# A change to a kernel

A Trainium2 kernel in Tile for eight cores. Each change is traced through the code before it is run; then its result is given, and at the end why.

## The inputs

From the reference program:

~~~python
kernel_name = 'mk_macaron_d1_jaxref_r8_4dd77e'
~~~

The reference program's inputs, by name, type and shape, before any split over the cores:

~~~text
L0_attn_x: bfloat16 [8, 512, 128]
L0_attn_w_q: bfloat16 [128, 128]
L0_attn_w_k: bfloat16 [128, 128]
L0_attn_w_v: bfloat16 [128, 128]
L0_attn_w_o: bfloat16 [128, 128]
L0_attn_rel_emb: bfloat16 [65, 8]
L0_ffn_Wg: bfloat16 [8, 128, 512]
L0_ffn_Wu: bfloat16 [8, 128, 512]
L0_ffn_Wd: bfloat16 [8, 512, 128]
~~~

## The kernel

This version passes the check below.

~~~python
import numpy as np
import ml_dtypes
import concourse.bass as bass
from concourse import mybir
ACT = mybir.ActivationFunctionType
ALU = mybir.AluOpType
BF = mybir.dt.bfloat16
F32 = mybir.dt.float32
I32 = mybir.dt.int32
L, C, H, D, E, F = 512, 128, 16, 8, 8, 512
NB = L // 128
HL = L // 2
def input_shard_spec():
    return {"L0_attn_x": (("core_a", "core_b", "hbm"), None, None)}
def _bf(a):
    return np.ascontiguousarray(a).astype(ml_dtypes.bfloat16)
def _consts():
    p = np.arange(128)
    d, j4, c4, h16 = p % 8, (p // 8) % 4, p // 32, p // 8
    inv = 1.0 / 10000.0 ** (np.arange(0, D, 2) / D)
    iv = inv[d // 2]
    angk = np.arange(L)[None, :] * iv[:, None]
    trigk = np.stack([np.cos(angk), np.sin(angk)], 1)
    qc = np.arange(128)
    pos = 16 * (qc // 4)[None, :] + 4 * c4[:, None] + (qc % 4)[None, :]
    angq = pos * iv[:, None]
    trigq = np.stack([np.cos(angq), np.sin(angq)], 1)
    trig = np.concatenate([trigq.reshape(128, 256), trigk.reshape(128, 1024)], 1)
    m4 = (j4[:, None] == np.arange(4)[None, :]) * 1.0
    sel = np.zeros((128, 4, 32))
    for c in range(4):
        for q in range(4):
            for dd in range(8):
                sel[32 * c + 8 * q + dd, c, dd] = 1.0
    p36 = np.zeros((128, 128))
    for i in range(4):
        for dd in range(8):
            p36[32 * i + dd, 8 * i + dd] = 1.0
        p36[32 * i + 8, 32 + i] = 1.0
    k, cc, bb, q4 = np.ogrid[0:128, 0:4, 0:8, 0:4]
    caus = (16 * bb + 4 * cc + q4 >= k) * 1.0
    a1 = np.zeros((128, 64))
    for j in range(32):
        a1[32 - j, j] += 1.0
        a1[0, j] -= 1.0
        a1[j + 1, 32 + j] += 1.0
        a1[0, 32 + j] -= 1.0
    same_d = d[:, None] == d[None, :]
    repk = np.stack([same_d & (h16[:, None] == (4 * g + j4)[None, :]) for g in range(4)], 1) * 1.0
    repq = np.stack([same_d & (c4[:, None] == c4[None, :]) & (j4[:, None] == j) for j in range(4)], 1) * 1.0
    cb = np.concatenate([sel.reshape(128, 128), p36, a1, repk.reshape(128, 512), repq.reshape(128, 512), caus.reshape(128, 128)], 1)
    return _bf(np.eye(128)), _bf(cb), m4.astype(np.float32), trig.astype(np.float32)
def kernel(tc, ins, outs):
    nc = tc.nc
    PE, DVE, SC, GP, SP = nc.tensor, nc.vector, nc.scalar, nc.gpsimd, nc.sync
    id_np, cb_np, cf_np, trig_np = _consts()
    id_d = nc.inline_tensor(id_np, name="cst_id")
    cb_d = nc.inline_tensor(cb_np, name="cst_bf")
    cf_d = nc.inline_tensor(cf_np, name="cst_f32")
    trig_d = nc.inline_tensor(trig_np, name="cst_trig")
    x_d = ins["L0_attn_x"]
    out_d = outs[0]
    WR = 272
    d_r = nc.dram_tensor("scr_r", [128 * WR], BF)
    d_t = nc.dram_tensor("scr_t", [128 * 1280], BF)
    d_j = nc.dram_tensor("scr_j", [256], BF)
    with tc.sbuf_pool(name="cst", bufs=1) as cst, tc.sbuf_pool(name="wrk", bufs=1) as wrk, tc.sbuf_pool(name="rot", bufs=3) as rot, tc.psum_pool(name="ps", bufs=1) as ps:
        x0 = cst.tile([128, NB, C], BF, name="x0")
        ident = cst.tile([128, 128], BF, name="ident")
        wg = cst.tile([128, E, F], BF, name="wg")
        wu = cst.tile([128, E, F], BF, name="wu")
        wd = cst.tile([128, E, 4, C], BF, name="wd")
        cb = cst.tile([128, cb_np.shape[1]], BF, name="cb")
        m4 = cst.tile([128, 4], F32, name="m4")
        trig = cst.tile([128, 1280], F32, name="trig")
        wqkvo = cst.tile([128, 4, C], BF, name="wqkvo")
        rel = cst.tile([33, D], BF, name="rel")
        rel0 = cst.tile([128, D], BF, name="rel0")
        zero = cst.tile([128, 1280], BF, name="zero")
        mhalf = cst.tile([128, 2], F32, name="mhalf")
        junk = cst.tile([128, 2], F32, name="junk")
        GP.memset(mhalf[:], -0.5)
        GP.memset(junk[:], 1.0)
        GP.tensor_tensor(junk[:, 0:1], junk[:, 0:1], mhalf[:, 0:1], ALU.pow)
        for hf in range(2):
            SP.dma_start(out=x0[:, 2 * hf:2 * hf + 2], in_=x_d[0, hf * HL:(hf + 1) * HL].rearrange("(p s) c -> p s c", s=2))
        SC.dma_start(out=ident[:], in_=id_d[:, :])
        def ld(eng, t, nm, e0, e1):
            if nm == "Wd":
                eng.dma_start(out=t[:, e0:e1], in_=ins["L0_ffn_Wd"][e0:e1].rearrange("e (j p) c -> p e j c", p=128))
            else:
                eng.dma_start(out=t[:, e0:e1], in_=ins["L0_ffn_" + nm][e0:e1].rearrange("e p f -> p e f"))
        ld(SP, wg, "Wg", 0, 1)
        ld(SC, wu, "Wu", 0, 1)
        ld(SP, wd, "Wd", 0, 1)
        ld(SC, wu, "Wu", 1, 2)
        for e0, e1 in ((1, 2), (2, 4), (4, 6), (6, 8)):
            ld(SP, wg, "Wg", e0, e1)
            if e0 > 1:
                ld(SP, wu, "Wu", e0, e1)
            ld(SP, wd, "Wd", e0, e1)
            if e0 == 2:
                SP.dma_start(out=rel[:], in_=ins["L0_attn_rel_emb"][0:33, :])
                SP.dma_start(out=cb[:], in_=cb_d[:, :])
                for i, n in enumerate("qkvo"):
                    SP.dma_start(out=wqkvo[:, i, :], in_=ins[f"L0_attn_w_{n}"][:, :])
        SP.dma_start(out=m4[:], in_=cf_d[:, :])
        SP.dma_start(out=rel0[:], in_=ins["L0_attn_rel_emb"][0:1, :].to_broadcast([128, D]))
        SP.dma_start(out=trig[:], in_=trig_d[:, :])
        sel = cb[:, 0:128].rearrange("p (c r) -> p c r", c=4)
        p36, a1 = cb[:, 128:164], cb[:, 256:320]
        repk = cb[:, 320:832].rearrange("p (g m) -> p g m", g=4)
        repq = cb[:, 832:1344].rearrange("p (g m) -> p g m", g=4)
        caus = cb[:, 1344:1472].rearrange("p (c q) -> p c q", c=4)
        trigq = trig[:, 0:256].rearrange("p (t q) -> p t q", t=2)
        trigk = trig[:, 256:1280].rearrange("p (t l) -> p t l", t=2)
        wT = cst.tile([128, 6, C], BF, name="wT")
        rw = cst.tile([128, WR], BF, name="rw")
        tw = cst.tile([128, 1280], BF, name="tw")
        vs = cst.tile([128, NB, H, 32], BF, name="vs")
        warm = cst.tile([128, 8], F32, name="warm")
        DVE.memset(warm[:], 0.0)
        SC.activation(warm[:], warm[:], ACT.Silu)
        def s_tile(nm):
            return ps.tile([128, 2, 512], F32, name=nm, tag="s", bufs=3)
        def y_tile(nm, tag, shape=(128, 512)):
            return ps.tile(list(shape), F32, name=nm, tag=tag, bufs=1)
        def ln_stats(xs, hf, nm):
            st = wrk.tile([128, 2, 6], F32, name=f"st{nm}")
            mv = wrk.tile([128, 2, 2], F32, name=f"mv{nm}")
            hv = wrk.tile([128, 2], F32, name=f"hv{nm}")
            rs = wrk.tile([128, 2], F32, name=f"rs{nm}")
            xh = wrk.tile([128, 2, C], BF, name=f"xh{nm}")
            for b in range(2):
                DVE.bn_stats(out=st[:, b], in_=xs[:, 2 * hf + b])
            for b in range(2):
                DVE.bn_aggr(out=mv[:, b], in_=st[:, b])
            DVE.tensor_scalar(hv[:], mv[:, :, 1], 1e-5, None, ALU.add)
            GP.tensor_tensor(rs[:], hv[:], mhalf[:], ALU.pow)
            for b in range(2):
                DVE.tensor_scalar(xh[:, b], xs[:, 2 * hf + b], mv[:, b, 0:1], rs[:, b:b + 1], ALU.subtract, ALU.mult)
            return xh
        def ln_transpose(xh, tp, xT, token_order):
            for b in range(2):
                PE.transpose(tp[:, b * 128:(b + 1) * 128], xh[:, b], ident[:])
            if token_order:
                DVE.tensor_copy(xT.rearrange("c (p s) -> c s p", s=2), tp[:, 0:HL].rearrange("c (s p) -> c s p", s=2))
            else:
                DVE.tensor_copy(xT, tp[:, 0:HL])
        chains = []
        def tick():
            for g in list(chains):
                if next(g, "end") == "end":
                    chains.remove(g)
        def drain():
            while chains:
                tick()
        def ffn_stream(xT, y, nm):
            pend = []
            started = [False, False]
            left = [E * 4 * 2] * 2
            def down(depth):
                if len(pend) <= depth:
                    return
                h, e, js, hs = pend.pop(0)
                for jj, j in enumerate(js):
                    for hi, hf in enumerate(hs):
                        for b in range(2):
                            left[hf] -= 1
                            col = (jj * len(hs) + hi) * HL + b * 128
                            PE.matmul(y[hf][:, b * 128:(b + 1) * 128], lhsT=h[:, col:col + 128], rhs=wd[:, e, j], start=not started[hf], stop=left[hf] < 2, skip_group_check=True)
                            started[hf] = True
            def step(e, js, hs, alt=False):
                p = s_tile("p" + nm)
                for w, t in ((wg, 0), (wu, 1)):
                    for jj, j in enumerate(js):
                        n = len(hs) * HL
                        PE.matmul(p[:, t, jj * n:(jj + 1) * n], lhsT=w[:, e, j * 128:(j + 1) * 128], rhs=xT[:, hs[0] * HL:hs[0] * HL + n], start=jj == 0, stop=True, skip_group_check=True)
                s = rot.tile([128, 512], BF, name="s" + nm, tag="fs")
                h = rot.tile([128, 512], BF, name="h" + nm, tag="fh", bufs=5)
                SC.activation(s[:], p[:, 0], ACT.Silu)
                if alt:
                    u = rot.tile([128, 512], BF, name="u" + nm, tag="fu")
                    SC.copy(out=u[:], in_=p[:, 1])
                    GP.tensor_tensor(h[:], u[:], s[:], ALU.mult)
                else:
                    DVE.tensor_tensor(h[:], p[:, 1], s[:], ALU.mult)
                pend.append((h, e, js, hs))
                down(2)
            def flush():
                while pend:
                    down(0)
            return step, flush
        def prep_weights():
            wps = ps.tile([128, 4, C], BF, name="wps", tag="s", bufs=3)
            for i in range(4):
                PE.transpose(wps[:, i], wqkvo[:, i], ident[:])
            DVE.tensor_scalar(wT[:, 0], wps[:, 0], float(D) ** -0.5, None, ALU.mult)
            DVE.tensor_copy(wT[:, 2], wps[:, 1])
            DVE.tensor_copy(wT[:, 4:6], wps[:, 2:4])
            yield
            for k in (0, 2):
                src = wT[:, k].rearrange("p (a t) -> p a t", t=2)
                dst = wT[:, k + 1].rearrange("p (a t) -> p a t", t=2)
                GP.tensor_scalar(dst[:, :, 0], src[:, :, 1], -1.0, None, ALU.mult)
                GP.tensor_copy(dst[:, :, 1], src[:, :, 0])
            GP.memset(zero[:], 0.0)
            SP.dma_start(out=d_r[:].rearrange("(p f) -> p f", p=128), in_=zero[:, 0:WR])
            SP.dma_start(out=d_t[:].rearrange("(p f) -> p f", p=128), in_=zero[:])
            GP.memset(vs[:], 0.0)
            GP.memset(vs[:, :, :, D:D + 1], 1.0)
            yield
            relrep = wrk.tile([33, 16, D], BF, name="relrep")
            GP.tensor_copy(relrep[:], rel[:].unsqueeze(1).to_broadcast([33, 16, D]))
            pr = s_tile("pr")
            PE.matmul(pr[:, 0, 0:32], lhsT=relrep[:].rearrange("p a b -> p (a b)"), rhs=a1[0:33, 32:64], start=True, stop=True)
            PE.matmul(pr[0:32, 1, 0:D], lhsT=a1[0:33, 0:32], rhs=rel[:], start=True, stop=True)
            xr = wrk.tile([128, 32], BF, name="xr")
            DVE.tensor_copy(xr[:], pr[:, 0, 0:32])
            xj = wrk.tile([32, D], BF, name="xj")
            DVE.tensor_copy(xj[:], pr[0:32, 1, 0:D])
            SP.dma_start(out=d_j[:].rearrange("(j d) -> j d", d=D), in_=xj[:])
            SP.dma_start(out=bass.AP(d_r, 113, [[8 * WR + 1, 16], [WR, 8], [1, 32]]), in_=xr[:])
            SP.dma_start(out=bass.AP(d_t, 0, [[1288, 128], [1, 256]]), in_=bass.AP(d_j, 0, [[0, 128], [1, 256]]))
            SP.dma_start(out=rw[:], in_=d_r[:].rearrange("(p f) -> p f", p=128))
            SP.dma_start(out=tw[:], in_=d_t[:].rearrange("(p f) -> p f", p=128))
            yield
        qbd = [cst.tile([128, 4, 4, 64], BF, name=f"qbd{i}") for i in range(2)]
        qb4 = [cst.tile([128, 4, 4, 64], BF, name=f"qb4{i}") for i in range(2)]
        ktr = cst.tile([128, 4, L], BF, name="ktr")
        x1 = cst.tile([128, NB, C], F32, name="x1")
        x2 = cst.tile([128, NB, C], F32, name="x2")
        xTa = [cst.tile([128, HL], BF, name=f"xTa{i}") for i in range(2)]
        xTc = cst.tile([128, L], BF, name="xTc")
        def prep_attn(hf, tpb, pvb):
            t0 = hf * HL
            xh = ln_stats(x1, hf, f"n{hf}")
            for _ in range(3 - hf):
                yield
            ln_transpose(xh, tpb(), xTa[hf][:], True)
            yield
            xT = xTa[hf]
            xc = xT[:].rearrange("p (n c q) -> p c n q", c=4, q=4)
            pq = s_tile("pq")
            for t in range(2):
                for g in range(4):
                    for c in range(4):
                        PE.matmul(pq[32 * c:32 * c + 32, 0, (t * 4 + g) * 64:(t * 4 + g + 1) * 64], lhsT=wT[:, t, 32 * g:32 * g + 32], rhs=xc[:, c], start=t == 0 and g == 0, stop=True, skip_group_check=True)
            for t in range(2):
                PE.matmul(pq[:, 1, t * HL:(t + 1) * HL], lhsT=wT[:, 2 + t], rhs=xT[:], start=t == 0, stop=True, skip_group_check=True)
            tq = rot.tile([128, 2, 4, 64], F32, name="tq", tag="tk", bufs=2)
            for t in range(2):
                DVE.tensor_tensor(tq[:, t], pq[:, 0, t * 256:(t + 1) * 256].rearrange("p (g q) -> p g q", g=4), trigq[:, t, hf * 64:hf * 64 + 64].unsqueeze(1).to_broadcast([128, 4, 64]), ALU.mult)
            qc = rot.tile([128, 4, 64], BF, name="qc", tag="qc", bufs=2)
            DVE.tensor_tensor(qc[:], tq[:, 0], tq[:, 1], ALU.add)
            for j in range(4):
                DVE.tensor_scalar(qbd[hf][:, j], qc[:], m4[:, j:j + 1], None, ALU.mult)
            tk = rot.tile([128, 2, HL], F32, name="tk", tag="tk", bufs=2)
            DVE.tensor_tensor(tk[:], pq[:, 1].rearrange("p (t l) -> p t l", t=2), trigk[:, :, t0:t0 + HL], ALU.mult)
            kT = rot.tile([128, HL], BF, name="kT", tag="kT", bufs=2)
            DVE.tensor_tensor(kT[:], tk[:, 0], tk[:, 1], ALU.add)
            yield
            pb = s_tile("pb")
            for j in range(4):
                PE.matmul(pb[:, j // 2, (j % 2) * 256:(j % 2 + 1) * 256], lhsT=repq[:, j], rhs=qc[:].rearrange("p g q -> p (g q)"), start=j % 2 == 0, stop=True, skip_group_check=True)
            DVE.tensor_tensor(
                qb4[hf][:].rearrange("p j g (n q) -> p (j g n) q", q=4),
                pb[:].rearrange("p a (m q) -> p (a m) q", q=4),
                m4[:].unsqueeze(1).to_broadcast([128, 256, 4]),
                ALU.mult,
            )
            yield
            pk = s_tile("pk")
            for g in range(4):
                PE.matmul(pk[:, g // 2, (g % 2) * HL:(g % 2 + 1) * HL], lhsT=repk[:, g], rhs=kT[:], start=g % 2 == 0, stop=True, skip_group_check=True)
            SC.copy(out=ktr[:, :, t0:t0 + HL], in_=pk[:].rearrange("p a (g l) -> p (a g) l", g=2))
            yield
            pv = pvb()
            for b in range(2):
                PE.matmul(pv[:, b * 128:(b + 1) * 128], lhsT=xT[:, b * 128:(b + 1) * 128], rhs=wT[:, 4], start=b == 0, stop=True, skip_group_check=True)
            for b in range(2):
                DVE.tensor_tensor(vs[:, 2 * hf + b, :, 0:D], pv[:, b * 128:(b + 1) * 128].rearrange("p (h d) -> p h d", d=D), rel0[:].unsqueeze(1).to_broadcast([128, H, D]), ALU.add)
            yield
        def block_cols(qb, kb):
            return range(8) if kb == qb else (range(2) if kb == qb - 1 else ())
        def scores(qb, kb):
            hf, w = qb // 2, (qb % 2) * 32
            bs = block_cols(qb, kb)
            pt = rot.tile([128, 4, H, 32], BF, name="pt", tag="pt", bufs=4)
            St = [s_tile("S"), s_tile("S")]
            Sv = [St[c // 2][:, c % 2].rearrange("p (g j q) -> p g j q", g=4, j=4) for c in range(4)]
            for g in range(4):
                for c in range(4):
                    r = slice(32 * c, 32 * c + 32)
                    PE.matmul(Sv[c][:, g], lhsT=ktr[r, g, kb * 128:kb * 128 + 128], rhs=qbd[hf][r, :, g, w:w + 32], start=g == 0, stop=g == 3 and not bs, skip_group_check=True)
            for b in bs:
                c0 = (144 if kb == qb else 16) - 16 * b
                for c in range(4):
                    r = slice(32 * c, 32 * c + 32)
                    PE.matmul(Sv[c][:, :, :, 4 * b:4 * b + 4], lhsT=rw[r, c0:c0 + 128], rhs=qb4[hf][r, :, :, w + 4 * b:w + 4 * b + 4].rearrange("p j g q -> p g j q"), start=False, stop=b == bs[-1], skip_group_check=True)
            for pr in range(2):
                pc = pt[:, 2 * pr:2 * pr + 2]
                SC.activation(pc.rearrange("p c h q -> p c (h q)"), St[pr][:], ACT.Exp)
                if kb == qb:
                    (GP, DVE)[pr].tensor_tensor(pc, pc, caus[:, 2 * pr:2 * pr + 2].unsqueeze(2).to_broadcast([128, 2, H, 32]), ALU.mult)
            return pt
        class Query:
            def __init__(self, qb):
                self.qb = qb
                self.ctx = y_tile("ctx", "c", (128, 4, 128))
                self.rb = y_tile("rb", "r", (128, 8, H, 4))
                self.rstart = [True] * 4
            def accumulate(self, kb, pt):
                qb, ctx, rb = self.qb, self.ctx, self.rb
                bs = block_cols(qb, kb)
                for g in range(4):
                    for i in range(4):
                        h = 4 * g + i
                        PE.matmul(ctx[32 * i:32 * i + 32, g].rearrange("p (b c q) -> p c b q", c=4, q=4), lhsT=vs[:, kb, h], rhs=pt[:, :, h].rearrange("p c (b q) -> p c b q", q=4), start=kb == 0 and g == 0, stop=False, skip_group_check=True)
                for m in range(len(bs) * 4):
                    b, c = m // 4, m % 4
                    t0 = (4 * m + (0 if kb == qb else 128)) * D
                    PE.matmul(rb[32 * c:32 * c + 32, b], lhsT=tw[:, t0:t0 + 32], rhs=pt[:, c, :, 4 * b:4 * b + 4], start=self.rstart[c], stop=kb == qb, skip_group_check=True)
                    self.rstart[c] = False
            def finish(self):
                qb, ctx, rb = self.qb, self.ctx, self.rb
                mm = rot.tile([128, 8, H, 4], BF, name="mm", tag="mm", bufs=2)
                DVE.tensor_tensor(mm[:].rearrange("p b h q -> p (b h) q"), rb[:].rearrange("p b h q -> p (b h) q"), m4[:].unsqueeze(1).to_broadcast([128, 128, 4]), ALU.mult)
                yield
                for c in range(4):
                    for i in range(4):
                        PE.matmul(
                            ctx[32 * i:32 * i + 32].rearrange("p g (b c q) -> p g b c q", c=4, q=4)[:, :, :, c, :],
                            lhsT=sel[:, c],
                            rhs=mm[:].rearrange("p b (g i) q -> p i g b q", i=4)[:, i],
                            start=False, stop=c == 3, skip_group_check=True,
                        )
                cs = rot.tile([128, 512], BF, name="cs", tag="cs", bufs=2)
                DVE.tensor_copy(cs[:], ctx[:].rearrange("p g q -> p (g q)"))
                yield
                la = s_tile("la")
                lv = la[:, 0, 0:144].rearrange("p (g m) -> p g m", g=4)
                for g in range(4):
                    PE.matmul(lv[:, g], lhsT=cs[:, 128 * g:128 * g + 128], rhs=p36, start=g == 0, stop=True, skip_group_check=True)
                rl = rot.tile([128, 4, 4], F32, name="rl", tag="rl", bufs=2)
                DVE.reciprocal(rl[:], lv[:, :, 32:36])
                cn = rot.tile([128, H, D], BF, name="cn", tag="cn", bufs=2)
                DVE.tensor_tensor(cn[:].rearrange("p (g i) d -> p g i d", g=4), lv[:, :, 0:32].rearrange("p g (i d) -> p g i d", i=4), rl[:].unsqueeze(3).to_broadcast([128, 4, 4, D]), ALU.mult)
                yield
                lt = la[:, 0, 256:320].bitcast(BF)
                PE.transpose(lt, cn[:].rearrange("p h d -> p (h d)"), ident[:])
                ct = rot.tile([128, 128], BF, name="ct", tag="ct", bufs=2)
                DVE.tensor_copy(ct[:].rearrange("p (s j) -> p j s", s=2), lt.rearrange("p (j s) -> p j s", s=2))
                yield
                r, hf = slice(64 * (qb % 2), 64 * (qb % 2) + 64), qb // 2
                for s2 in range(2):
                    PE.matmul(la[r, 1, s2 * C:(s2 + 1) * C], lhsT=ct[:, 64 * s2:64 * s2 + 64], rhs=wT[:, 5], start=s2 == 0, stop=True, skip_group_check=True)
                DVE.tensor_tensor(x2[r, 2 * hf:2 * hf + 2].rearrange("p s c -> p (s c)"), la[r, 1, 0:2 * C], x1[r, 2 * hf:2 * hf + 2].rearrange("p s c -> p (s c)"), ALU.add)
                if qb % 2:
                    xh = ln_stats(x2, hf, f"c{hf}")
                    yield
                    yield
                    yield
                    tp = ps.tile([128, 512], BF, name="tpc", tag="s" if hf == 0 else "r", bufs=3 if hf == 0 else 1)
                    ln_transpose(xh, tp, xTc[:, hf * HL:(hf + 1) * HL], False)
        def collect(hf, yo):
            every = cst.tile([128, 8, HL], BF, name=f"every{hf}")
            with tc.collective(replica_groups=[list(range(8))], shared_outs=[every[:]], sems=1) as cc:
                (recv,) = cc.sems
                cc.remote_dma_broadcast_einops(every[:], yo[:].rearrange("p b c -> p (b c)"), remote_sem=recv, repeat="R p f -> S p R f")
                cc.wait_inc(recv, 16, acquire=[every[:]])
            for i in range(2):
                eng = (SP, SC)[i]
                eng.dma_start(out=out_d[4 * i:4 * i + 4, hf * HL:(hf + 1) * HL].rearrange("r (p s) c -> p r (s c)", s=2), in_=every[:, 4 * i:4 * i + 4])
        with tc.manual_schedule(engines={mybir.EngineType.Activation, mybir.EngineType.PE}):
            xT1 = cst.tile([128, L], BF, name="xT1")
            for hf in range(2):
                xh = ln_stats(x0, hf, f"a{hf}")
                tp = ps.tile([128, 512], BF, name="tp1", tag="s", bufs=3)
                ln_transpose(xh, tp, xT1[:, hf * HL:(hf + 1) * HL], False)
            y = [y_tile(f"y1{hf}", "cr"[hf]) for hf in range(2)]
            step, flush = ffn_stream(xT1, y, "a")
            E1 = 2
            for e in range(E1):
                for j in range(4):
                    step(e, [j], [0, 1])
            def evict(hf, dst, src):
                DVE.scalar_tensor_tensor(dst, y[hf][:, 0:HL], 0.5, src[:, 2 * hf:2 * hf + 2].rearrange("p b c -> p (b c)"), ALU.mult, ALU.add)
            def evict1(hf):
                evict(hf, x1[:, 2 * hf:2 * hf + 2].rearrange("p b c -> p (b c)"), x0)
            for e in range(E1, 8):
                for j in range(0, 4, 2):
                    if e == 4 and j == 0:
                        chains.append(prep_weights())
                    step(e, [j, j + 1], [0])
                    tick()
            n = 0
            for e in range(E1, 8):
                for j in range(0, 4, 2):
                    step(e, [j, j + 1], [1], alt=n % 2 == 1 and n < 10)
                    if n == 2:
                        evict1(0)
                        chains.append(prep_attn(0, lambda: y[0][:, HL:512].bitcast(BF), lambda: y[0][:, 0:HL]))
                    if n >= 2:
                        tick()
                    n += 1
            drain()
            units = [(qb, kb) for qb in range(NB) for kb in range(qb + 1)]
            qs = {}
            def consume(p):
                qb, kb, pt = p
                if kb == 0:
                    qs[qb] = Query(qb)
                qs[qb].accumulate(kb, pt)
                if kb == qb:
                    g = qs[qb].finish()
                    next(g)
                    chains.append(g)
            pend = []
            for n, (qb, kb) in enumerate(units):
                pend.append((qb, kb, scores(qb, kb)))
                if n == 0:
                    flush()
                    evict1(1)
                    chains.append(prep_attn(1, lambda: ps.tile([128, 512], BF, name="tpa", tag="s", bufs=3), lambda: s_tile("pv")[:, 0]))
                tick()
                if len(pend) > 2:
                    consume(pend.pop(0))
                tick()
            for p in pend:
                consume(p)
                tick()
            y = [None, None]
            yo = [cst.tile([128, 2, C], BF, name=f"yo{hf}") for hf in range(2)]
            y[0] = y_tile("y20", "c")
            step, flush = ffn_stream(xTc, y, "b")
            n = 0
            for hf in range(2):
                if hf == 1:
                    drain()
                    y[1] = y_tile("y21", "r")
                for e in range(8):
                    for j in range(0, 4, 2):
                        step(e, [j, j + 1], [hf])
                        tick()
                        n += 1
                        if n == 19:
                            evict(0, yo[0][:].rearrange("p b c -> p (b c)"), x2)
                            collect(0, yo[0])
            flush()
            evict(1, yo[1][:].rearrange("p b c -> p (b c)"), x2)
        collect(1, yo[1])
~~~

## The check

Each version is built for the chip and then run in the instruction-level simulator with its race detector on. The run must end, and the outputs must be finite and agree with the reference within bounds. A version can fail by a data race, a semaphore race, a deadlock, NaN or inf, wrong values, a read of memory that it has not written, or a refusal by the build. The simulator fills memory that was never written with NaN and refuses most reads of bytes that still belong to an earlier tile. Tile gives a tile its slot at its first write; tiles of one tag take their slots in the order in which the code first writes them, while other ready work may be reordered; a deadlock over slots is found when the kernel is built.

## Change 1, to the kernel above

~~~diff
--- before.py
+++ after.py
@@ -120,6 +120,8 @@
         vs = cst.tile([128, NB, H, 32], BF, name="vs")
         warm = cst.tile([128, 8], F32, name="warm")
         DVE.memset(warm[:], 0.0)
+        idle = cst.tile([128, 512], BF, name="idle")
+        DVE.memset(idle[:], 0.0)
         SC.activation(warm[:], warm[:], ACT.Silu)
         def s_tile(nm):
             return ps.tile([128, 2, 512], F32, name=nm, tag="s", bufs=3)
@@ -147,6 +149,9 @@
                 DVE.tensor_copy(xT.rearrange("c (p s) -> c s p", s=2), tp[:, 0:HL].rearrange("c (s p) -> c s p", s=2))
             else:
                 DVE.tensor_copy(xT, tp[:, 0:HL])
+        def keep_clock(t, n):
+            for _ in range(n):
+                PE.matmul(t, lhsT=idle[:, 0:128], rhs=idle[:], start=True, stop=True, skip_group_check=True)
         chains = []
         def tick():
             for g in list(chains):
@@ -155,7 +160,7 @@
         def drain():
             while chains:
                 tick()
-        def ffn_stream(xT, y, nm):
+        def ffn_stream(xT, y, nm, depth=2):
             pend = []
             started = [False, False]
             left = [E * 4 * 2] * 2
@@ -177,7 +182,7 @@
                         n = len(hs) * HL
                         PE.matmul(p[:, t, jj * n:(jj + 1) * n], lhsT=w[:, e, j * 128:(j + 1) * 128], rhs=xT[:, hs[0] * HL:hs[0] * HL + n], start=jj == 0, stop=True, skip_group_check=True)
                 s = rot.tile([128, 512], BF, name="s" + nm, tag="fs")
-                h = rot.tile([128, 512], BF, name="h" + nm, tag="fh", bufs=5)
+                h = rot.tile([128, 512], BF, name="h" + nm, tag="fh", bufs=6)
                 SC.activation(s[:], p[:, 0], ACT.Silu)
                 if alt:
                     u = rot.tile([128, 512], BF, name="u" + nm, tag="fu")
@@ -186,7 +191,7 @@
                 else:
                     DVE.tensor_tensor(h[:], p[:, 1], s[:], ALU.mult)
                 pend.append((h, e, js, hs))
-                down(2)
+                down(depth)
             def flush():
                 while pend:
                     down(0)
@@ -302,7 +307,7 @@
                 pc = pt[:, 2 * pr:2 * pr + 2]
                 SC.activation(pc.rearrange("p c h q -> p c (h q)"), St[pr][:], ACT.Exp)
                 if kb == qb:
-                    (GP, DVE)[pr].tensor_tensor(pc, pc, caus[:, 2 * pr:2 * pr + 2].unsqueeze(2).to_broadcast([128, 2, H, 32]), ALU.mult)
+                    (DVE if pr or qb == 3 else GP).tensor_tensor(pc, pc, caus[:, 2 * pr:2 * pr + 2].unsqueeze(2).to_broadcast([128, 2, H, 32]), ALU.mult)
             return pt
         class Query:
             def __init__(self, qb):
@@ -335,34 +340,35 @@
                             rhs=mm[:].rearrange("p b (g i) q -> p i g b q", i=4)[:, i],
                             start=False, stop=c == 3, skip_group_check=True,
                         )
-                cs = rot.tile([128, 512], BF, name="cs", tag="cs", bufs=2)
+                cs = rot.tile([128, 512], BF, name="cs", tag="cs", bufs=3)
                 DVE.tensor_copy(cs[:], ctx[:].rearrange("p g q -> p (g q)"))
+                done[qb] = cs
+        done = {}
+        def project(hf):
+            la = ps.tile([128, 512], F32, name="la", tag="r", bufs=1)
+            lv = la[:, 0:288].rearrange("p (k g m) -> p k g m", k=2, g=4)
+            for k in range(2):
+                for g in range(4):
+                    PE.matmul(lv[:, k, g], lhsT=done[2 * hf + k][:, 128 * g:128 * g + 128], rhs=p36, start=k == 0 and g == 0, stop=True, skip_group_check=True)
+            rl = rot.tile([128, 8, 4], F32, name="rl", tag="rl", bufs=2)
+            DVE.reciprocal(rl[:], la[:, 0:288].rearrange("p (k m) -> p k m", m=36)[:, :, 32:36])
+            cn = rot.tile([128, 2, C], BF, name="cn", tag="cn", bufs=2)
+            DVE.tensor_tensor(cn[:].rearrange("p k (g i d) -> p (k g) i d", g=4, i=4), la[:, 0:288].rearrange("p (k m) -> p k m", m=36)[:, :, 0:32].rearrange("p k (i d) -> p k i d", i=4), rl[:].unsqueeze(3).to_broadcast([128, 8, 4, D]), ALU.mult)
+            yield
+            lt = la[:, 288:416].bitcast(BF)
+            for k in range(2):
+                PE.transpose(lt[:, 128 * k:128 * k + 128], cn[:, k], ident[:])
+            ct = rot.tile([128, 2, 128], BF, name="ct", tag="ct", bufs=2)
+            DVE.tensor_copy(ct[:].rearrange("p s j -> p j s"), lt.rearrange("p (j s) -> p j s", s=2))
+            yield
+            for s2 in range(2):
+                PE.matmul(la[:, s2 * C:(s2 + 1) * C], lhsT=ct[:, s2], rhs=wT[:, 5], start=s2 == 0, stop=True, skip_group_check=True)
+            DVE.tensor_tensor(x2[:, 2 * hf:2 * hf + 2].rearrange("p s c -> p (s c)"), la[:, 0:2 * C], x1[:, 2 * hf:2 * hf + 2].rearrange("p s c -> p (s c)"), ALU.add)
+            xh = ln_stats(x2, hf, f"c{hf}")
+            for _ in range(3):
                 yield
-                la = s_tile("la")
-                lv = la[:, 0, 0:144].rearrange("p (g m) -> p g m", g=4)
-                for g in range(4):
-                    PE.matmul(lv[:, g], lhsT=cs[:, 128 * g:128 * g + 128], rhs=p36, start=g == 0, stop=True, skip_group_check=True)
-                rl = rot.tile([128, 4, 4], F32, name="rl", tag="rl", bufs=2)
-                DVE.reciprocal(rl[:], lv[:, :, 32:36])
-                cn = rot.tile([128, H, D], BF, name="cn", tag="cn", bufs=2)
-                DVE.tensor_tensor(cn[:].rearrange("p (g i) d -> p g i d", g=4), lv[:, :, 0:32].rearrange("p g (i d) -> p g i d", i=4), rl[:].unsqueeze(3).to_broadcast([128, 4, 4, D]), ALU.mult)
-                yield
-                lt = la[:, 0, 256:320].bitcast(BF)
-                PE.transpose(lt, cn[:].rearrange("p h d -> p (h d)"), ident[:])
-                ct = rot.tile([128, 128], BF, name="ct", tag="ct", bufs=2)
-                DVE.tensor_copy(ct[:].rearrange("p (s j) -> p j s", s=2), lt.rearrange("p (j s) -> p j s", s=2))
-                yield
-                r, hf = slice(64 * (qb % 2), 64 * (qb % 2) + 64), qb // 2
-                for s2 in range(2):
-                    PE.matmul(la[r, 1, s2 * C:(s2 + 1) * C], lhsT=ct[:, 64 * s2:64 * s2 + 64], rhs=wT[:, 5], start=s2 == 0, stop=True, skip_group_check=True)
-                DVE.tensor_tensor(x2[r, 2 * hf:2 * hf + 2].rearrange("p s c -> p (s c)"), la[r, 1, 0:2 * C], x1[r, 2 * hf:2 * hf + 2].rearrange("p s c -> p (s c)"), ALU.add)
-                if qb % 2:
-                    xh = ln_stats(x2, hf, f"c{hf}")
-                    yield
-                    yield
-                    yield
-                    tp = ps.tile([128, 512], BF, name="tpc", tag="s" if hf == 0 else "r", bufs=3 if hf == 0 else 1)
-                    ln_transpose(xh, tp, xTc[:, hf * HL:(hf + 1) * HL], False)
+            tp = ps.tile([128, 512], BF, name="tpc", tag="s" if hf == 0 else "r", bufs=3 if hf == 0 else 1)
+            ln_transpose(xh, tp, xTc[:, hf * HL:(hf + 1) * HL], False)
         def collect(hf, yo):
             every = cst.tile([128, 8, HL], BF, name=f"every{hf}")
             with tc.collective(replica_groups=[list(range(8))], shared_outs=[every[:]], sems=1) as cc:
@@ -370,17 +376,18 @@
                 cc.remote_dma_broadcast_einops(every[:], yo[:].rearrange("p b c -> p (b c)"), remote_sem=recv, repeat="R p f -> S p R f")
                 cc.wait_inc(recv, 16, acquire=[every[:]])
             for i in range(2):
-                eng = (SP, SC)[i]
+                eng = (SP, SC if hf else SP)[i]
                 eng.dma_start(out=out_d[4 * i:4 * i + 4, hf * HL:(hf + 1) * HL].rearrange("r (p s) c -> p r (s c)", s=2), in_=every[:, 4 * i:4 * i + 4])
         with tc.manual_schedule(engines={mybir.EngineType.Activation, mybir.EngineType.PE}):
             xT1 = cst.tile([128, L], BF, name="xT1")
+            keep_clock(s_tile("warmup")[:, 0], 9)
             for hf in range(2):
                 xh = ln_stats(x0, hf, f"a{hf}")
                 tp = ps.tile([128, 512], BF, name="tp1", tag="s", bufs=3)
                 ln_transpose(xh, tp, xT1[:, hf * HL:(hf + 1) * HL], False)
             y = [y_tile(f"y1{hf}", "cr"[hf]) for hf in range(2)]
             step, flush = ffn_stream(xT1, y, "a")
-            E1 = 2
+            E1 = 1
             for e in range(E1):
                 for j in range(4):
                     step(e, [j], [0, 1])
@@ -397,7 +404,7 @@
             n = 0
             for e in range(E1, 8):
                 for j in range(0, 4, 2):
-                    step(e, [j, j + 1], [1], alt=n % 2 == 1 and n < 10)
+                    step(e, [j, j + 1], [1], alt=n % 2 == 1 and n < 12)
                     if n == 2:
                         evict1(0)
                         chains.append(prep_attn(0, lambda: y[0][:, HL:512].bitcast(BF), lambda: y[0][:, 0:HL]))
@@ -416,37 +423,69 @@
                     g = qs[qb].finish()
                     next(g)
                     chains.append(g)
-            pend = []
-            for n, (qb, kb) in enumerate(units):
-                pend.append((qb, kb, scores(qb, kb)))
-                if n == 0:
-                    flush()
-                    evict1(1)
-                    chains.append(prep_attn(1, lambda: ps.tile([128, 512], BF, name="tpa", tag="s", bufs=3), lambda: s_tile("pv")[:, 0]))
-                tick()
-                if len(pend) > 2:
-                    consume(pend.pop(0))
-                tick()
-            for p in pend:
-                consume(p)
-                tick()
-            y = [None, None]
+            flush()
+            evict1(1)
+            yb = y[1]
+            chains.append(prep_attn(1, lambda: yb[:, HL:512].bitcast(BF), lambda: s_tile("pv")[:, 0]))
+            tick()
+            pts = []
+            def S(n):
+                qb, kb = units[n]
+                pts.append((qb, kb, scores(qb, kb)))
+            def cons(n):
+                consume(pts[n])
+            S(0)
+            S(1)
+            S(2)
+            tick()
+            tick()
+            cons(0)
+            tick()
+            S(3)
+            tick()
+            cons(1)
+            tick()
+            S(4)
+            cons(2)
+            tick()
+            S(5)
+            chains.append(project(0))
+            tick()
+            cons(3)
+            tick()
+            S(6)
+            tick()
+            cons(4)
+            S(7)
+            tick()
+            cons(5)
+            tick()
+            S(8)
+            tick()
+            cons(6)
+            S(9)
+            tick()
+            cons(7)
+            tick()
+            cons(8)
             yo = [cst.tile([128, 2, C], BF, name=f"yo{hf}") for hf in range(2)]
             y[0] = y_tile("y20", "c")
-            step, flush = ffn_stream(xTc, y, "b")
-            n = 0
+            step, flush = ffn_stream(xTc, y, "b", 3)
+            seq = [(e, j) for e in range(8) for j in range(0, 4, 2)]
             for hf in range(2):
                 if hf == 1:
                     drain()
                     y[1] = y_tile("y21", "r")
-                for e in range(8):
-                    for j in range(0, 4, 2):
-                        step(e, [j, j + 1], [hf])
-                        tick()
-                        n += 1
-                        if n == 19:
-                            evict(0, yo[0][:].rearrange("p b c -> p (b c)"), x2)
-                            collect(0, yo[0])
+                for n, (e, j) in enumerate(seq):
+                    step(e, [j, j + 1], [hf])
+                    if hf == 0 and n == 0:
+                        cons(9)
+                    if hf == 0 and n == 4:
+                        chains.append(project(1))
+                    tick()
+                    if hf == 1 and n == 4:
+                        evict(0, yo[0][:].rearrange("p b c -> p (b c)"), x2)
+                        collect(0, yo[0])
             flush()
             evict(1, yo[1][:].rearrange("p b c -> p (b c)"), x2)
         collect(1, yo[1])
~~~

### Trace

1. Hunks in order.
- `idle` [128,512] bf16 in `cst` (1 KiB per partition), zeroed on DVE.
- `keep_clock`: n matmuls into one PSUM view.
- `ffn_stream` gains `depth`; tag `fh` goes from 5 to 6 slots.
- The qb 3 diagonal mask moves wholly to DVE.
- `finish` stops after `done[qb] = cs`; `cs` has 3 slots.
- New `project(hf)` handles two query blocks with `la` in tag `r` (one bank).
- `collect(0)` issues both stores from SP.
- Nine warm-up matmuls go into an `s` tile.
- `E1` becomes 1; the `alt` bound becomes 12.
- The attention loop is written out by hand, `prep_attn(1)` transposes into `yb`, and the second FFN has depth 3 with cons(9), `project(1)` and the first collect at new places.

2. Warm-up. Does anything read unwritten bytes? `DVE.memset(idle[:], 0.0)` covers all 512 columns before `lhsT=idle[:, 0:128], rhs=idle[:]`. The output is 512 fp32, one bank. All nine writes are on PE, each with start=True, and nobody reads the tile, so its slot is released after the ninth. Operands are bf16 in SBUF and output is in PSUM: legal.

3. First FFN with E1=1. Down count per half: e=0 gives 4 steps × 2 = 8; e=1..7 gives 14 steps × 2 js × 2 b = 56; the total of 64 equals `left`. Is y[0] complete at `evict1(0)` with n=2? The last two half-0 entries are pending when half 1 begins; n=0 pops one and n=1 pops the other. Complete. Half 1 has 14 steps, with ticks from n=2 and then `drain()`. `prep_weights` starts at e=4, and its remaining ticks fall in e=4 and 5.

4. `prep_attn(1)` against tag `r`. y11 holds `r` and is read by `evict1(1)` after `flush()`. The chain yields `3 - hf` = 2 times: tick 1 does ln_stats, tick 2 is empty, tick 3 transposes into `yb[:, HL:512].bitcast(BF)` (512 bf16, 256 used). Ticks 2 and 3 are the pair after S(2), so the transpose precedes cons(0), whose `rb` is the next `r` tile. Had it come one tick later, PE would be stuck behind `rb`; it does not. The DVE copy to `xTa[1]` releases y11.

5. Producers before consumers in the hand schedule.
- Tick 4 (after cons(0)) writes `qbd[1]`; S(3)=(2,0) reads it and has no relative columns.
- Tick 5 (after S(3)) writes `qb4[1]`.
- Tick 6 (after cons(1)) writes `ktr[256:512]`.
- S(4)=(2,1) uses `qb4[1]`: written.
- Tick 7 (after cons(2)) writes `vs` blocks 2 and 3.
- S(5)=(2,2) uses the second half of `ktr`: written. cons(5) uses `vs[2]`: written.

6. `pt` with four slots. S(4) reuses S(0)'s slot after cons(0); S(5) follows cons(1), S(6) cons(2), S(7) cons(3), S(8) cons(4), S(9) cons(5). In the list every one of those consumes precedes the write, so PE's and ACT's fixed orders cannot wait backwards.

7. Tag `c`: y10, ctx0, ctx1, ctx2, ctx3, y20. ctx0 is copied to `cs` in the tick after cons(0), before cons(1) starts ctx1. ctx1 goes out in the tick after cons(2), before cons(3). ctx2 goes in the tick after cons(5), before cons(6). For ctx3, cons(9) runs at half 0, n=0, and that same iteration's tick issues the `sel` matmuls and copy. Is y20 written sooner? `down(3)` returns while len ≤ 3, so the first pop is at n=3. Ordered.

8. Tag `r`: y11, rb0, rb1, la(0), rb2, rb3, la(1), tpc(1), y21. `project(0)` is appended after S(5); its first tick needs `done[0]` and `done[1]`, and `done[1]` was set in the tick after cons(2). Its three working ticks are after S(5), after cons(3), and after S(6). Could rb2 interpose at cons(3)? `block_cols(2,0)` is empty, so no rb matmul happens there; the first is in cons(4), after `la`'s last matmul in PE order. rb3 likewise waits until cons(8), with rb2 read by `mm` at cons(5). No circular wait.

9. Remainder of both projections. For half 0, yields occur after S(6), S(7) and cons(5), and the tick after S(8) writes `tpc` in `s` and `xTc[:, 0:256]`, before the second FFN. `project(1)` starts at n=4, after `done[3]`; its tpc is at n=9, in `r` after `la`'s DVE add. `drain()` precedes y21, and half 1 reads `xTc` afterwards.

10. `cs` has three slots: `done[3]` reuses `done[0]`'s slot at n=0, after `project(0)` read it. The `done` closure is assigned in kernel scope before any `finish` runs.

11. `la` contents. lv is 2×4×36 = 288 columns; lt is 288:416 = 128 fp32 = 256 bf16; the total is within 512. The first matmul alone has start; the Trainium skill's PSUM page says a start clears the bits of the whole bank, and later matmuls overwrite where bits are clear, so all eight groups land in disjoint columns. Transposes follow `cn`, whose reads together with `rl`'s cover lv. The output projection rewrites 0:256 with its own start after `ct` has read lt. Nothing accumulates across those clears, and data dependencies separate PE and DVE in the bank.

12. Values in `project`. cs column m is token m of the block, so lt column 128k+m is token m+128k of the half, equal to 2j+s. `ct` [s,j] is filled from "(j s)", and `ct[:, s2]` gives partition j, matching x1's layout token = 256hf+2p+s. The old code had the same map with 64 rows per block. `rl` is [128,8,4], and lv viewed as 8×36 with 32:36 gives the denominators. `cn`'s (k g) merges because 4×32 = 128. Each DVE op has one PSUM input.

13. Second FFN. Three half-0 entries remain at the boundary; half-1 n=0,1,2 pop them. `evict(0)` at n=4 reads a complete y[0]. `evict` looks up `y` when it is called, so it sees y20 and y21; `yb` keeps y11. `fh` at 6 exceeds the four entries momentarily pending.

14. `collect(0)`: both stores from SP read `every` after the wait with `acquire`, and write disjoint ranks. The qb 3 mask on DVE has SBUF operands only, on the same partitions.

15. Weighing: no fault was met. The riskiest new access is `la` and `rb` sharing the one `r` slot; `block_cols(2,0)` being empty and the tick after `S(6)` standing before `cons(4)` close it. The next riskiest is the `yb` transpose, closed by the two ticks before `cons(0)`. The forecast is that the build finds no slot cycle and the values agree.

Verdict before the run: it passes the check (chance of passing: 90 in 100).

### Result

The version passed the check.

## Why change 1 passed

A near version deadlocked:

~~~text
concourse.bass_interp.DeadlockException: Deadlock detected!
Tile rb_1241 (needed by I-1308, InstMatmult from kernel.py::328) is waiting for a slot of tag 'r' of pool 'ps' (bufs=1); all of that tag's slots are held by la_1279.
If the tiles on a line above must be live at the same time, raise bufs= for their tag or give some of them another tag.
Core 0, ins I-1309, InstMatmult from kernel.py::328 deadlocked waiting for instruction I-1308, InstMatmult from kernel.py::328 to start in instruction I-1309
Core 0, ins I-1310, InstMatmult from kernel.py::328 deadlocked waiting for instruction I-1309, InstMatmult from kernel.py::328 to start in instruction I-1310
[cut]
~~~

From that version to this one:

~~~diff
--- before.py
+++ after.py
@@ -450,7 +450,8 @@
             tick()
             S(5)
+            chains.append(project(0))
+            tick()
             cons(3)
             tick()
-            chains.append(project(0))
             S(6)
             tick()
~~~

The tightest place is tag `r`, with `bufs=1`: the slot passes from `rb` of query block 1 to `la` of `project(0)`, then to `rb` of query block 2. `la` is used in three stages split by `yield`, and its last matmul stands in the third. PE follows the code order under `manual_schedule`, so all three stages must come before the first matmul into the next `rb`.

That matmul is in `cons(4)`. `cons(3)` is unit (2, 0), for which `block_cols` returns the empty tuple `()`, so it creates the `rb` tile without writing it. This version runs the stages in the ticks after `S(5)`, after `cons(3)` and after `S(6)`, all before `cons(4)`.

The near version appended `project(0)` after `cons(3)` and its tick. Only the tick after `S(6)` remained before `cons(4)`, enough for stage one. The `rb` matmul then stood on PE ahead of `la`'s transposes and last matmuls, while `la` held the slot. The message names exactly this: `rb_1241` waits for tag `r`, held by `la_1279`.

The rule, from the code and the message: a one-slot tile's last use must precede, on an engine in code order, the next tile's first write. The near version gives no program for the chip.

The trace in hindsight. The forecast was right. Step 8 decided it: "Its three working ticks are after S(5), after cons(3), and after S(6)", with `block_cols(2,0)` empty. Recounted, that holds, and the near version's message confirms that `la` and `rb` compete for the slot.

Steps 4, 5, 7 and 9 also recount: the `yb` transpose is in the third tick, before `cons(0)`; `y20` is first written at n=3; `tpc` of half 1 comes at n=9.

The pass settles the slot order of tags `r` and `c` at build, and agreement of the values in the simulator. Step 4's claim that one tick later would block PE is not run.

To carry over. When a generator that holds a one-slot PSUM tile is moved in a hand-ordered PE schedule, count the ticks up to the next tile's first real write, skipping units whose column range is empty, and check that they cover the generator's last use of the slot.
